# A change to a kernel

A Trainium2 kernel in Tile for eight cores. Each change is traced through the code before it is run; then its result is given, and at the end why.

## The inputs

From the reference program:

~~~python
kernel_name = 'mk_cond_resid_d2_seqx_r4_b4075b'
~~~

The reference program's inputs, by name, type and shape, before any split over the cores:

~~~text
x: bfloat16 [64, 64, 256]
cond_1024: bfloat16 [64, 256]
L0_cond_weight: bfloat16 [512, 512]
L0_cond_bias: bfloat16 [512]
L1_cond_gate_w: bfloat16 [768, 4]
L1_cond_gate_b: bfloat16 [4]
L1_cond_time_w: bfloat16 [256, 8]
L1_cond_time_b: bfloat16 [8]
L1_cond_ew1: bfloat16 [4, 256, 1024]
L1_cond_eb1: bfloat16 [4, 1024]
L1_cond_ew2: bfloat16 [4, 1024, 256]
L1_cond_eb2: bfloat16 [4, 256]
L1_cond_sw1: bfloat16 [256, 1024]
L1_cond_sb1: bfloat16 [1024]
L1_cond_sw2: bfloat16 [1024, 256]
L1_cond_sb2: bfloat16 [256]
~~~

## The kernel

This version passes the check below.

~~~python
import numpy as np
from contextlib import ExitStack
import concourse.bass as bass
from concourse import mybir
from concourse.libnrt import PhysicalAddress
from concourse.replica_groups import get_dma_mask_from_physical, logical_to_physical_core_id
BF = mybir.dt.bfloat16
F32 = mybir.dt.float32
ALU = mybir.AluOpType
ACT = mybir.ActivationFunctionType
ENG = mybir.EngineType
AX = mybir.AxisListType
TB = 8
T = 64
U = 256
E = 4
HEAD = 21
GROUPS = [(0, 6), (6, 13), (13, 21), (21, 28), (28, 35), (35, 42), (42, 50), (50, 57), (57, 64)]
COL = 0.513
WINDOW = 632.0
MM = 27.0
W1 = {4: 2, 0: 6, 1: 9, 3: 13, 2: 17}
W2 = {4: 4, 0: 8, 1: 11, 3: 15, 2: 19}
BLOCKS = [(0, 16), (16, 32), (32, 48), (48, 57), (57, 64)]
def live(g):
    t0, t1 = GROUPS[g]
    drop = (2,) if t1 <= HEAD else (1,) if t0 >= HEAD and t1 <= 2 * HEAD else ()
    return [e for e in (0, 1, 3, 2) if e not in drop]
def input_shard_spec():
    ax = ("core_a", "core_b", "hbm")
    return {"x": (ax, None, None), "cond_1024": (ax, None)}
def kernel(tc, ins, outs):
    nc = tc.nc
    out = outs[0]
    ng = len(GROUPS)
    with ExitStack() as es:
        cp = es.enter_context(tc.sbuf_pool(name="const", bufs=1))
        wk = es.enter_context(tc.sbuf_pool(name="work", bufs=2))
        x = ins["x"]
        xtok = cp.tile([128, 4, U], BF, name="xtok")
        w0 = cp.tile([128, 4, 512], BF, name="w0")
        w0d = ins["L0_cond_weight"][:, :].rearrange("(k p) n -> p k n", p=128)
        h0 = cp.tile([TB, U], BF, name="h0")
        brow = cp.tile([128, 512], BF, name="brow")
        rows = cp.tile([128, 128], BF, name="rows")
        def load_x(g, eng):
            eng.dma_start(out=xtok[:, g, :], in_=x[:, 16 * g:16 * g + 16, :].rearrange("b t u -> t b u"))
        nc.sync.dma_start(out=w0[:, 2:4, :], in_=w0d[:, 2:4, :])
        nc.scalar.dma_start(out=w0[:, 0:2, :], in_=w0d[:, 0:2, :])
        load_x(0, nc.sync)
        nc.scalar.dma_start(out=h0[:], in_=ins["cond_1024"][:, :])
        nc.vector.memset(brow[:], 0.0)
        nc.vector.memset(brow[0:1, 0:256], 1.0)
        nc.scalar.dma_start(out=brow[1:2, :], in_=ins["L0_cond_bias"][None, :])
        nc.scalar.preload_act_table_set("gelu_apprx_tanh_and_others")
        ident = cp.tile([128, 128], BF, name="ident")
        warm = cp.tile([128, 512], BF, name="warm")
        nc.gpsimd.memset(warm[:], 0.0)
        nc.gpsimd.memset(ident[:], 1.0)
        nc.gpsimd.affine_select(out=ident[:], in_=ident[:], compare_op=ALU.is_equal, fill=0.0, base=0,
                                pattern=[[-1, 128]], channel_multiplier=1)
        ones = cp.tile([128, 128], BF, name="ones")
        nc.gpsimd.memset(ones[:], 1.0)
        D0 = [[cp.tile([128, 8, 4], F32, name=f"d0_{q}{i}") for i in range(2)] for q in range(2)]
        for q in range(2):
            for i in range(2):
                nc.gpsimd.memset(D0[q][i][:, :, 0], 0.0)
                nc.gpsimd.memset(D0[q][i][:, :, 1], -1.0)
                nc.gpsimd.memset(D0[q][i][:, :, 3], 1.0)
        for g in range(1, 4):
            load_x(g, nc.sync)
        nc.vector.memset(rows[:], 0.0)
        w1 = [cp.tile([128, 2, 1024], BF, name=f"w1_{e}") for e in range(5)]
        w2 = [cp.tile([128, 8, U], BF, name=f"w2_{e}") for e in range(5)]
        for e in (4, 0, 1, 3, 2):
            a, b = (ins["L1_cond_sw1"][:, :], ins["L1_cond_sw2"][:, :]) if e == 4 else (ins["L1_cond_ew1"][e, :, :], ins["L1_cond_ew2"][e, :, :])
            nc.sync.dma_start(out=w1[e][:], in_=a.rearrange("(k p) n -> p k n", p=128))
            nc.sync.dma_start(out=w2[e][:], in_=b.rearrange("(k p) n -> p k n", p=128))
        rx = [cp.tile([64, u1 - u0, U], BF, name=f"rx{b}") for b, (u0, u1) in enumerate(BLOCKS)]
        nc.gpsimd.dma_start(out=rows[0:32, :], in_=ins["L1_cond_eb1"][:, :].rearrange("e (c p) -> (e c) p", p=128))
        nc.gpsimd.dma_start(out=rows[32:40, :], in_=ins["L1_cond_sb1"][:].rearrange("(c p) -> c p", p=128))
        nc.gpsimd.dma_start(out=rows[40:48, :], in_=ins["L1_cond_eb2"][:, :].rearrange("e (c p) -> (e c) p", p=128))
        nc.gpsimd.dma_start(out=rows[48:50, :], in_=ins["L1_cond_sb2"][:].rearrange("(c p) -> c p", p=128))
        gw = cp.tile([128, 6, E], BF, name="gw")
        nc.gpsimd.dma_start(out=gw[:], in_=ins["L1_cond_gate_w"][:, :].rearrange("(a p) e -> p a e", p=128))
        tw = cp.tile([128, 2, 8], BF, name="tw")
        nc.gpsimd.dma_start(out=tw[:], in_=ins["L1_cond_time_w"][:, :].rearrange("(k p) e -> p k e", p=128))
        gb = cp.tile([TB, 12], BF, name="gb")
        nc.gpsimd.dma_start(out=gb[:, 0:4], in_=ins["L1_cond_gate_b"][None, :].broadcast_to([TB, 4]))
        nc.gpsimd.dma_start(out=gb[:, 4:12], in_=ins["L1_cond_time_b"][None, :].broadcast_to([TB, 8]))
        GT = cp.tile([128, 4, 2, E], BF, name="GT")
        gs = cp.tile([128, 6, E], F32, name="gs")
        nc.gpsimd.tensor_scalar(out=gs[:, 0:2, :], in0=gw[:, 0:2, :], scalar1=1.0 / 64, scalar2=None, op0=ALU.mult)
        nc.gpsimd.tensor_scalar(out=gs[:, 2:6, :], in0=gw[:, 2:6, :], scalar1=1.0 / 43, scalar2=None, op0=ALU.mult)
        nc.gpsimd.tensor_tensor(out=GT[:, 0], in0=gs[:, 0:2, :], in1=gs[:, 2:4, :], op=ALU.add)
        nc.gpsimd.tensor_tensor(out=GT[:, 1], in0=gs[:, 0:2, :], in1=gs[:, 4:6, :], op=ALU.add)
        nc.gpsimd.tensor_tensor(out=gs[:, 0:2, :], in0=gs[:, 0:2, :], in1=gs[:, 2:4, :], op=ALU.add)
        nc.gpsimd.tensor_tensor(out=GT[:, 2], in0=gs[:, 0:2, :], in1=gs[:, 4:6, :], op=ALU.add)
        nc.gpsimd.tensor_scalar(out=GT[:, 3], in0=GT[:, 2], scalar1=0.5, scalar2=None, op0=ALU.mult)
        for b in range(len(BLOCKS)):
            nc.gpsimd.tensor_copy(rx[b][:, 0, 0:4], GT[0:64, 3, 0, :])
        xT = cp.tile([128, 2, T * TB], BF, name="xT")
        hT0 = cp.tile([128, 2, TB], BF, name="hT0")
        H0 = cp.tile([128, 2, TB], BF, name="H0")
        rowsT = cp.tile([128, 50], F32, name="rowsT")
        D1 = [cp.tile([128, 16, 4], F32, name=f"d1_{i}") for i in range(2)]
        hist = cp.tile([128, T, 16, 4], BF, name="hist")
        x1T = cp.tile([128, 2, T * TB], BF, name="x1T")
        base = cp.tile([128, 2, T * TB], BF, name="base")
        ysb = [cp.tile([128, 2, T * TB], BF, name=f"y{e}") for e in range(E)]
        prod = [cp.tile([128, 2, T * TB], BF, name=f"pr{e}") for e in range(E)]
        mine = [cp.tile([128, U], BF, name=f"mine{b}") for b in range(len(BLOCKS))]
        S = cp.tile([128, 5, 16], BF, name="S")
        nc.gpsimd.memset(prod[2][:, :, 0:HEAD * TB], 0.0)
        nc.gpsimd.memset(prod[1][:, :, HEAD * TB:2 * HEAD * TB], 0.0)
        pR = es.enter_context(tc.psum_pool(name="pR", bufs=1))
        R = [[pR.tile([128, T, TB], F32, name=f"R{j}{q}") for q in range(2)] for j in range(2)]
        banks = [pR.tile([128, 512], F32, name=f"bank{i}") for i in range(4)]
        idle = list(range(4))
        act_q, dve_q, pe_q, pre_q, l1_q, l2_q = [], [], [], [], [], []
        def take(shape):
            i = idle.pop(0)
            n = int(np.prod(shape))
            v = banks[i][:, 0:n]
            return i, v if len(shape) == 1 else v.rearrange("p (a b) -> p a b", a=shape[0])
        clock = [0]
        def xpose(g, cut):
            bk, p = take([2, 128])
            for k in range(2):
                nc.tensor.matmul(p[:, k, :], lhsT=xtok[:, g, k * 128:(k + 1) * 128], rhs=ident[:], start=True, stop=True)
            def copy(c0, c1):
                nc.vector.tensor_copy(xT[:, :, g * 128 + c0:g * 128 + c1], p[:, :, c0:c1])
                if c1 == 128:
                    idle.append(bk)
                    have[g] = clock[0]
            for c0, c1 in zip((0,) + cut, cut + (128,)):
                dve_q.append((200.0, lambda c0=c0, c1=c1: copy(c0, c1)))
        def pre(j, q, t0, t1, first):
            o = R[j][q][:, t0:t1, :]
            col = slice(j * 256 + q * 128, j * 256 + q * 128 + 128)
            res = []
            for i, (lhsT, rhs) in enumerate(((w0[:, 0, col], xT[:, 0, t0 * TB:t1 * TB]), (w0[:, 1, col], xT[:, 1, t0 * TB:t1 * TB]),
                                             (brow[:, col], ones[:, 0:(t1 - t0) * TB]))):
                res.append(((t1 - t0) * TB / 2.4 + 3, lambda: have.get(t0 // 16, 99) < clock[0],
                            lambda i=i, lhsT=lhsT, rhs=rhs: nc.tensor.matmul(o, lhsT=lhsT, rhs=rhs, start=first and i == 0, stop=False, skip_group_check=True)))
            return res
        have = {}
        always = lambda: True
        free = lambda: len(idle) > 0
        def keep_warm(n):
            for _ in range(n):
                nc.tensor.matmul(banks[idle[0]][:], lhsT=warm[:, 0:128], rhs=warm[:], start=True, stop=True)
        with tc.manual_schedule(engines={ENG.PE, ENG.DVE}):
            keep_warm(8)
            nc.vector.tensor_scalar(out=w0[:, 2:4, :], in0=w0[:, 2:4, :], scalar1=0.5, scalar2=None, op0=ALU.mult)
            xpose(0, (64,))
            hb0, p = take([2, TB])
            for k in range(2):
                nc.tensor.matmul(p[:, k, :], lhsT=h0[:, k * 128:(k + 1) * 128], rhs=ident[0:TB, 0:TB], start=True, stop=True)
            keep_warm(1)
            dve_q.pop(0)[1]()
            nc.vector.tensor_scalar(out=H0[:], in0=p, scalar1=2.0, scalar2=None, op0=ALU.mult)
            nc.vector.tensor_copy(D1[0][:, :, 1:3], p.rearrange("p k b -> p (k b)")[:, :, None].to_broadcast([128, 16, 2]))
            dve_q.append((80.0, lambda: (nc.vector.tensor_copy(hT0[:], p), idle.append(hb0))))
            hflat = hT0[:].rearrange("p k b -> p (k b)")
            for q in range(2):
                for j in range(2):
                    for _, _, go in pre(j, q, 0, 8, True):
                        go()
        def ffn(g):
            t0, t1 = GROUPS[g]
            s = slice(t0 * TB, t1 * TB)
            n = (t1 - t0) * TB
            cpb = 4
            mm = max(25.0, n * COL)
            blocks = [b for b, (u0, u1) in enumerate(BLOCKS) if u0 < t1 and t0 < u1]
            hs, p1, p2, done, last = {}, {}, {}, {}, {}
            by_dve = {}
            on_dve = lambda e, c: by_dve.get((e, c // cpb))
            def bias(e, c):
                def go():
                    if c % cpb == 0:
                        if tail:
                            by_dve[e, c // cpb] = not gate and not dve_q and clk["DVE"] < clk["PE"] + 300.0
                        else:
                            by_dve[e, c // cpb] = sum(i[0] for i in dve_q) < 190 and clock[0] < T - 2
                        p1[e] = take([cpb, n])
                    if c == 0:
                        hs[e] = wk.tile([128, 8, 104], BF, name="hs", bufs=4)
                        done[e] = []
                        last[e] = 0
                    if on_dve(e, c):
                        return 0.0
                    r0 = e * 8 + c
                    nc.tensor.matmul(p1[e][1][:, c % cpb:c % cpb + 2, :], lhsT=rows[:], rhs=ident[:, r0:r0 + 2, None].to_broadcast([128, 2, n]),
                                     start=(c % cpb == 0), stop=False, skip_group_check=True)
                return (2 * n * COL, lambda: c % cpb or (len(idle) > 1 and clock[0] >= W1[e]), go,
                        lambda: 0.0 if c % cpb else free_at.get(idle[0], 0.0) if len(idle) > 1 else None)
            def l1(e, c, k):
                def go():
                    nc.tensor.matmul(p1[e][1][:, c % cpb, :], lhsT=w1[e][:, k, c * 128:c * 128 + 128], rhs=x1T[:, k, s],
                                     start=(on_dve(e, c) and c % cpb == 0 and k == 0), stop=(k == 1), skip_group_check=True)
                    if c % cpb == cpb - 1 and k == 1:
                        bk, pt = p1[e]
                        o = hs[e][:, c + 1 - cpb:c + 1, 0:n]
                        def gelu(src, slot):
                            if slot == "l1":
                                idle.append(bk)
                                free_at[bk] = clk["ACT"] + 150.0
                            nc.scalar.activation(out=o, in_=src, func=ACT.Gelu_apprx_tanh)
                            done[e].append(clk["ACT"] + 174.0 if tail else 0.0)
                            last[e] = clock[0]
                        def add():
                            r0 = e * 8 + c + 1 - cpb
                            hb = wk.tile([128, cpb, 104], F32, name="hb", bufs=3)
                            idle.append(bk)
                            free_at[bk] = clk["DVE"] + 150.0
                            nc.vector.tensor_tensor(out=hb[:, :, 0:n], in0=pt, in1=rowsT[:, r0:r0 + cpb, None].to_broadcast([128, cpb, n]), op=ALU.add)
                            act_q.append((cpb * n / 1.2 + 52.0, lambda: gelu(hb[:, :, 0:n], "hb"), clock[0], 9999.0))
                        if on_dve(e, c):
                            dve_q.append((cpb * n / 0.96 + 65.0, add))
                        else:
                            act_q.append((cpb * n / 1.2 + 52.0, lambda: gelu(pt, "l1"), clock[0], off[0]))
                return (mm, always, go, lambda: 0.0)
            def l2(e, m, c):
                def ready():
                    return c > 0 or (clock[0] >= W2[e] and len(done.get(e, ())) == 8 // cpb and last[e] < clock[0] and (m == 1 or len(idle) > 0))
                def go():
                    if m == 0 and c == 0:
                        p2[e] = take([2, n])
                    bk, pt = p2[e]
                    nc.tensor.matmul(pt[:, m, :], lhsT=w2[e][:, c, m * 128:m * 128 + 128], rhs=hs[e][:, c, 0:n], start=(c == 0), stop=(c == 7))
                    if m == 1 and c == 7:
                        def evac():
                            idle.append(bk)
                            free_at[bk] = clk["DVE"] + 150.0
                            for b in blocks:
                                todo[b, e] -= 1
                                got[b, e] = clk["DVE"] + 128.0
                            if e == 4:
                                for k in range(2):
                                    nc.vector.scalar_tensor_tensor(out=base[:, k, s], in0=pt[:, k, :], scalar=rowsT[:, 48 + k:49 + k], in1=x1T[:, k, s],
                                                                   op0=ALU.add, op1=ALU.add)
                            else:
                                nc.vector.tensor_tensor(out=ysb[e][:, :, s], in0=pt, in1=rowsT[:, 40 + 2 * e:42 + 2 * e, None].to_broadcast([128, 2, n]), op=ALU.add)
                        dve_q.append(((2 * n if e == 4 else 2 * n) / 0.96 + (130.0 if e == 4 else 65.0), evac))
                def when():
                    if m == 0 and c == 0 and not idle or len(done.get(e, ())) <= c // cpb:
                        return None
                    return max(done[e][c // cpb], free_at.get(idle[0], 0.0) if m == 0 and c == 0 else 0.0)
                return (mm, ready, go, when)
            for e in [4] + live(g):
                for c0 in range(0, 8, cpb):
                    l1_q.extend(bias(e, c) for c in range(c0, c0 + cpb, 2))
                    l1_q.extend(l1(e, c, k) for c in range(c0, c0 + cpb) for k in range(2))
                l2_q.extend(l2(e, m, c) for m in range(2) for c in range(8))
        todo = {(b, e): sum(u0 < t1 and t0 < u1 and e in [4] + live(g) for g, (t0, t1) in enumerate(GROUPS))
                for b, (u0, u1) in enumerate(BLOCKS) for e in range(5)}
        off = [0.0]
        tail = []
        got = {}
        free_at = {}
        clk = {"PE": 250.0, "ACT": 250.0, "DVE": 250.0}
        def run_pe(budget):
            off[0] = 216.0
            while True:
                for src in (pe_q, l2_q, l1_q):
                    if src and budget >= 0.6 * src[0][0] and src[0][1]():
                        break
                else:
                    return budget
                cost, _, go = src.pop(0)[:3]
                if go() == 0.0:
                    continue
                off[0] += cost
                budget -= cost
        def run_act(until):
            at = 566.0
            while act_q:
                cost, go, step, ready = act_q[0]
                start = at if step < clock[0] else max(at, ready + 200.0)
                if start + cost > until:
                    break
                act_q.pop(0)
                go()
                at = start + cost
        def run_dve(at):
            while dve_q and at + dve_q[0][0] <= 1500.0:
                cost, go = dve_q.pop(0)
                go()
                at += cost
        def x1_of(g):
            s = slice(*GROUPS[g])
            for k in range(2):
                v = lambda a: a[:, k, GROUPS[g][0] * TB:GROUPS[g][1] * TB].rearrange("p (t b) -> p t b", b=TB)
                nc.vector.scalar_tensor_tensor(out=v(x1T), in0=hist[:, s, k * TB:(k + 1) * TB, 3], scalar=0.5, in1=v(xT), op0=ALU.mult, op1=ALU.add)
        def region_sum(i, a, t0, t1):
            with nc.allow_low_precision(reason="fp32 sums, rounded once as matmul operands"):
                nc.vector.reduce_sum(S[:, i, :].rearrange("p (k b) -> p k b", b=TB), a[:, :, t0 * TB:t1 * TB].rearrange("p k (t b) -> p k b t", b=TB), axis=AX.X)
        def last_sum():
            with nc.allow_low_precision(reason="fp32 sums, rounded once as matmul operands"):
                nc.vector.reduce_sum(S[:, 4, :], hist[:, 57:62, :, 3].rearrange("p t j -> p j t"), axis=AX.X)
        smod = cp.tile([TB, 8], F32, name="smod")
        silu = cp.tile([128, 2, TB], BF, name="silu")
        th = cp.tile([128, 16], F32, name="th")
        def mod_act():
            nc.scalar.activation(out=th[:], in_=hflat, func=ACT.Tanh, scale=0.5)
        def mod_dve():
            nc.vector.tensor_scalar(out=th[:], in0=th[:], scalar1=0.5, scalar2=0.5, op0=ALU.mult, op1=ALU.add)
            nc.vector.tensor_tensor(out=silu[:].rearrange("p k b -> p (k b)"), in0=th[:], in1=hflat, op=ALU.mult)
        pm = []
        def mod_pe():
            bk, pt = take([8])
            pm.append(pt[0:TB, :])
            for k in range(2):
                nc.tensor.matmul(pm[0], lhsT=silu[:, k, :], rhs=tw[:, k, :], start=(k == 0), stop=(k == 1))
            def fin():
                idle.append(bk)
                nc.vector.tensor_tensor(out=smod[:], in0=pm[0], in1=gb[:, 4:12], op=ALU.add)
            g2 = cp.tile([TB, 4], F32, name="g2")
            dve_q.append((80.0, fin))
            dve_q.append((200.0, lambda: nc.vector.tensor_scalar(out=smod[:, 0:4], in0=smod[:, 0:4], scalar1=1.0, scalar2=None, op0=ALU.add)))
            dve_q.append((200.0, lambda: nc.vector.tensor_tensor(out=g2[:], in0=smod[:, 0:4], in1=gb[:, 0:4], op=ALU.mult)))
            dve_q.append((200.0, lambda: nc.vector.tensor_tensor(out=smod[:, 4:8], in0=smod[:, 4:8], in1=g2[:], op=ALU.add)))
        def rows_pe():
            bk, pr = take([128])
            nc.tensor.matmul(pr, lhsT=rows[:], rhs=ident[:], start=True, stop=True)
            def fin():
                idle.append(bk)
                nc.vector.tensor_copy(rowsT[:], pr[:, 0:50])
            dve_q.append((110.0, fin))
        pz, pzb = [], []
        def gate_mm(r, k, lhsT, first=False, last=False):
            if not pz:
                pzb[:], pt = [idle[0]], take([E])[1]
                pz.append(pt[0:TB, :])
            nc.tensor.matmul(pz[0], lhsT=lhsT, rhs=GT[:, r, k, :], start=first, stop=last, skip_group_check=True)
        def gate_early():
            res = []
            for i, r in enumerate((0, 1, 2, 2, 3)):
                for k in range(2):
                    first = i == 0 and k == 0
                    res.append((MM, free if first else always, lambda r=r, k=k, i=i, first=first: gate_mm(r, k, S[:, i, k * TB:(k + 1) * TB], first=first)))
            return res
        def gate_late(t):
            for k in range(2):
                gate_mm(3, k, hist[:, t, k * TB:(k + 1) * TB, 3], last=(t == T - 1 and k == 1))
        gend = {t1: g for g, (t0, t1) in enumerate(GROUPS)}
        gend = {t1: g for g, (t0, t1) in enumerate(GROUPS)}
        with tc.manual_schedule(engines={ENG.PE, ENG.Activation, ENG.DVE}):
            for t in range(T):
                clock[0] = t
                par = t % 2
                for k in range(2):
                    rhs = H0[:, k, :] if t == 0 else hist[:, t - 1, k * TB:(k + 1) * TB, 3]
                    for q in range(2):
                        for j in range(2):
                            col = j * 256 + q * 128
                            nc.tensor.matmul(R[j][q][:, t, :], lhsT=w0[:, 2 + k, col:col + 128], rhs=rhs,
                                             start=False, stop=True, skip_group_check=True)
                for q in range(2):
                    nc.scalar.activation(out=D0[q][par][:, :, 2], in_=R[0][q][:, t, :], func=ACT.Tanh, scale=0.5)
                    nc.scalar.activation(out=D1[par][:, q * TB:(q + 1) * TB, 0:4:3].rearrange("p i j -> p j i"),
                                         in_=R[1][q][:, t, None, :].to_broadcast([128, 2, TB]), func=ACT.Tanh)
                for q in range(2):
                    nc.vector.tensor_tensor_scan(out=hist[:, t, q * TB:(q + 1) * TB, :].rearrange("p i j -> p (i j)"),
                                                 data0=D0[q][par][:].rearrange("p i j -> p (i j)"),
                                                 data1=D1[par][:, q * TB:(q + 1) * TB, :].rearrange("p i j -> p (i j)"),
                                                 initial=0.0, op0=ALU.mult, op1=ALU.add)
                if t == 0:
                    for g in range(4):
                        for q in range(2):
                            for j in range(2):
                                pre_q += pre(j, q, max(8, 16 * g), 16 * g + 16, False)
                if 1 <= t <= 3:
                    pe_q.append((110.0, free, lambda g=t: xpose(g, ())))
                if t == 1:
                    act_q.append((110.0, mod_act, 0, 0.0))
                if t == 2:
                    dve_q.append((150.0, mod_dve))
                if t == 40:
                    pe_q.insert(0, (2 * MM, free, mod_pe))
                if t == 3:
                    pe_q.append((56.0, free, rows_pe))
                for i, at, a, t0, t1 in ((0, 22, x1T, 0, 21), (1, 44, x1T, 21, 42), (3, 47, xT, 57, 64), (2, 57, x1T, 42, 57)):
                    if t == at:
                        dve_q.append((61.0 + 16 * (t1 - t0), lambda i=i, a=a, t0=t0, t1=t1: region_sum(i, a, t0, t1)))
                if t == 61:
                    dve_q.insert(0, (160.0, last_sum))
                if t == 62:
                    pe_q[0:0] = gate_early()
                if t == 63:
                    pe_q.insert(0, (2 * MM, always, lambda: gate_late(62)))
                npre = 0
                while npre < min(3, len(pre_q)) and pre_q[npre][1]():
                    npre += 1
                left = run_pe(WINDOW - 66.0 * npre)
                if left > 270 and t > 0 and idle:
                    keep_warm(2 if left > 530 else 1)
                for _ in range(npre):
                    pre_q.pop(0)[2]()
                a_load, d_load = sum(i[0] for i in act_q), sum(i[0] for i in dve_q) + (130.0 + 16 * (GROUPS[gend[t + 1]][1] - GROUPS[gend[t + 1]][0]) if t + 1 in gend else 0.0)
                by_act = t + 1 < T and d_load > 453.0 - 370.0 * (a_load <= 485.0) and d_load - 540.0 > a_load - 620.0
                run_act(1065.0 if by_act else 1195.0)
                at = 960.0
                if by_act:
                    nc.scalar.activation(out=D1[1 - par][:, :, 1:3], in_=hist[:, t, :, 3:4].to_broadcast([128, 16, 2]), func=ACT.Copy, scale=0.5)
                elif t + 1 < T:
                    nc.vector.tensor_scalar(out=D1[1 - par][:, :, 1:3], in0=hist[:, t, :, 3:4].to_broadcast([128, 16, 2]), scalar1=0.5, scalar2=None,
                                            op0=ALU.mult)
                    at = 1047.0
                if t + 1 in gend:
                    g = gend[t + 1]
                    x1_of(g)
                    at += 130.0 + 2 * TB * (GROUPS[g][1] - GROUPS[g][0])
                    ffn(g)
                run_dve(at)
        wv = cp.tile([128, E, TB], BF, name="wv")
        def gate_ops():
            V = nc.vector
            til = lambda n, sh: cp.tile(sh, F32, name=n)
            z, d, q, den, pr, rank = (til(n, [TB, E]) for n in ("z", "d", "q", "den", "pr", "rank"))
            m, s2, gt, both = til("m", [TB, 1]), til("s2", [TB, 1]), til("gt", [TB, E, E]), til("both", [TB, 2 * E])
            wd = cp.tile([TB, E, TB], BF, name="wd")
            res = []
            def op(name, deps, go, cost=73.0, eng="DVE"):
                res.append((name, deps, go, cost, eng))
            op("z", ["pz"], lambda: V.tensor_tensor(out=z[:], in0=pz[0], in1=smod[:, 0:4], op=ALU.mult))
            op("z2", ["z"], lambda: V.tensor_tensor(out=z[:], in0=z[:], in1=smod[:, 4:8], op=ALU.add))
            op("m", ["z2"], lambda: V.reduce_max(m[:], z[:], axis=AX.X))
            op("c0", ["z2"], lambda: V.tensor_tensor(out=gt[:, 0, :], in0=z[:], in1=z[:, 0:1].to_broadcast([TB, E]), op=ALU.is_gt))
            op("d", ["m"], lambda: V.tensor_scalar(out=d[:], in0=z[:], scalar1=m[:, 0:1], scalar2=None, op0=ALU.subtract), 131.0)
            op("q", ["d"], lambda: nc.scalar.activation(out=q[:], in_=d[:], func=ACT.Tanh, scale=0.5), 97.0, "ACT")
            for e in range(1, E):
                op("c", ["z2"], lambda e=e: V.tensor_tensor(out=gt[:, e, 0:e], in0=z[:, 0:e], in1=z[:, e:e + 1].to_broadcast([TB, e]), op=ALU.is_ge))
                op("c", ["z2"], lambda e=e: V.tensor_tensor(out=gt[:, e, e:E], in0=z[:, e:E], in1=z[:, e:e + 1].to_broadcast([TB, E - e]), op=ALU.is_gt))
            op("rank", ["c"], lambda: V.reduce_sum(rank[:], gt[:], axis=AX.X), 85.0)
            op("den", ["q"], lambda: V.tensor_scalar(out=den[:], in0=q[:], scalar1=-1.0, scalar2=1.0, op0=ALU.mult, op1=ALU.add))
            op("rec", ["den"], lambda: V.reciprocal(den[:], den[:]), 94.0)
            op("pr", ["rec"], lambda: V.scalar_tensor_tensor(out=pr[:], in0=q[:], scalar=1.0, in1=den[:], op0=ALU.add, op1=ALU.mult))
            op("both", ["pr", "rank"], lambda: V.scalar_tensor_tensor(out=both[:, 0:E], in0=rank[:], scalar=1.5, in1=pr[:], op0=ALU.is_lt, op1=ALU.mult))
            op("both2", ["pr"], lambda: V.tensor_scalar(out=both[:, E:2 * E], in0=pr[:], scalar1=1e-8, scalar2=None, op0=ALU.mult))
            op("s2", ["both", "both2"], lambda: V.reduce_sum(s2[:], both[:], axis=AX.X))
            op("rec2", ["s2"], lambda: V.reciprocal(s2[:], s2[:]))
            op("wd", ["rec2"], lambda: V.scalar_tensor_tensor(out=wd[:], in0=both[:, 0:E, None].to_broadcast([TB, E, TB]), scalar=s2[:, 0:1],
                                                              in1=ident[0:TB, None, 0:TB].to_broadcast([TB, E, TB]), op0=ALU.mult, op1=ALU.mult), 163.0)
            pw = banks[pzb[0]][:, 0:E * TB].rearrange("p (e b) -> p e b", e=E)
            op("pw", ["wd"], lambda: nc.tensor.matmul(pw, lhsT=ones[0:TB, 0:128], rhs=wd[:], start=True, stop=True), 125.0, "PE")
            def spread():
                V.tensor_copy(wv[:], pw)
                idle.append(pzb[0])
                free_at[pzb[0]] = clk["DVE"] + 150.0
            op("wv", ["pw"], spread, 98.0)
            return res
        regions = {0: [(0, 512)], 1: [(0, 168), (336, 512)], 2: [(168, 512)], 3: [(0, 512)]}
        nb = len(BLOCKS)
        made = {}
        def product(b, e):
            for lo, hi in regions[e]:
                lo, hi = max(lo, BLOCKS[b][0] * TB), min(hi, BLOCKS[b][1] * TB)
                if lo < hi:
                    nt = (hi - lo) // TB
                    v = lambda a: a[:, :, lo:hi].rearrange("p k (t b) -> p k t b", b=TB)
                    nc.vector.tensor_tensor(out=v(prod[e]), in0=v(ysb[e]), in1=wv[:, e, None, None, :].to_broadcast([128, 2, nt, TB]), op=ALU.mult)
        def combine(b, i):
            c0, c1 = BLOCKS[b][0] * TB, BLOCKS[b][1] * TB
            if b not in po:
                po[b] = take([U])
            bk, pt = po[b]
            a = base if i == 4 else prod[i]
            added[b].append(i)
            for k in range(2):
                nc.tensor.matmul(pt[0:c1 - c0, k * 128:(k + 1) * 128], lhsT=a[:, k, c0:c1], rhs=ident[:],
                                 start=(len(added[b]) == 1 and k == 0), stop=(len(added[b]) == 5), skip_group_check=True)
            if len(added[b]) == 5:
                def copy():
                    nc.scalar.copy(mine[b][0:c1 - c0, :], pt[0:c1 - c0, :])
                    idle.append(bk)
                    free_at[bk] = clk["ACT"] + 150.0
                act_q.insert(0, (264.0, copy))
        po, added = {}, {b: [] for b in range(nb)}
        with tc.manual_schedule(engines={ENG.PE, ENG.Activation, ENG.DVE}):
            gate_late(T - 1)
            gate = gate_ops()
            tail.append(True)
            ends = {"pz": 386.0 + 70.0}
            lat = {"PE": 200.0, "ACT": 150.0, "DVE": 128.0}
            queues = {"ACT": [(i, 0.0) for i in act_q], "DVE": [(i, 0.0) for i in dve_q]}
            act_q.clear()
            dve_q.clear()
            def run(eng, start, cost, go):
                clk[eng] = start + cost
                go()
                for name, q in (("ACT", act_q), ("DVE", dve_q)):
                    queues[name] += [(i, clk[eng] + lat[eng]) for i in q]
                    q.clear()
            while True:
                best = []
                for k, (name, deps, go, cost, eng) in enumerate(gate):
                    if any(g[4] == eng for g in gate[:k]):
                        continue
                    if all(x in ends for x in deps) and not any(x == g[0] for g in gate for x in deps):
                        best.append((max([clk[eng]] + [ends[x] for x in deps]), -1, eng, cost, go, ("gate", k)))
                hold = min([i[0] for i in best if i[2] == "DVE"], default=1e9)
                for eng in ("ACT", "DVE"):
                    if queues[eng]:
                        (item, at) = queues[eng][0]
                        start = max(clk[eng], at)
                        if eng == "ACT" or start + item[0] < hold + 60.0:
                            best.append((start, 0, eng, item[0], item[1], ("queue", eng)))
                if not gate:
                    for b in range(nb):
                        if (b, 4) not in made and todo[b, 4] == 0:
                            made[b, 4] = got.get((b, 4), 0.0) + 50.0
                    ready = [(b, e) for b in range(nb) for e in range(E) if todo[b, e] == 0 and (b, e) not in made]
                    if ready:
                        b, e = ready[0]
                        n = (BLOCKS[b][1] - BLOCKS[b][0]) * TB
                        best.append((max(clk["DVE"], got.get((b, e), 0.0), ends["wv"]), 1, "DVE", 70.0 + n * 1.04, lambda b=b, e=e: product(b, e), ("made", (b, e))))
                    nxt = min((b for b in range(nb) if len(added[b]) < 5), default=nb)
                    if nxt < nb and (added[nxt] or idle):
                        terms = [(made[nxt, e], e) for e in range(5) if (nxt, e) in made and e not in added[nxt]]
                        if terms:
                            at, e = min(terms)
                            best.append((max(clk["PE"], at + 50.0, 0.0 if added[nxt] else free_at.get(idle[0], 0.0)), 0, "PE", 132.0, lambda e=e: combine(nxt, e), None))
                for r, q in ((1, l2_q), (2, l1_q)):
                    if q and q[0][3]() is not None:
                        best.append((max(clk["PE"], q[0][3]()), r, "PE", q[0][0], q[0][2], ("pe", q)))
                if not best:
                    break
                start, _, eng, cost, go, kind = min(best, key=lambda i: i[:2])
                if kind and kind[0] == "pe":
                    kind[1].pop(0)
                if kind and kind[0] == "queue":
                    queues[eng].pop(0)
                if kind and kind[0] == "made":
                    made[kind[1]] = start + cost + 128.0
                old = clk[eng]
                run(eng, start, cost, lambda: (None if go() != 0.0 else clk.__setitem__(eng, old)))
                if kind and kind[0] == "gate":
                    ends[gate[kind[1]][0]] = clk[eng] + lat[eng]
                    del gate[kind[1]]
        with tc.collective(replica_groups=[list(range(8))], shared_outs=[r[:] for r in rx], sems=nb) as cc:
            for arm in tc.SwitchCoreId([ENG.Pool, ENG.SP], n=128):
                rank = arm.logical % 8
                root = PhysicalAddress.from_phys(logical_to_physical_core_id(arm.logical - rank))
                spread = lambda phys: [i for i in range(16) if get_dma_mask_from_physical(phys, root.phys) >> i & 1]
                if rank:
                    engines = spread(arm.pa.phys)
                    for b, (u0, u1) in enumerate(BLOCKS):
                        cc.remote_dma_fused([bass.RemoteDMATransfer(
                            pieces=[([bass.Src(mine[b][8 * t:8 * t + 8, :])],
                                     [bass.Dst(rx[b][8 * rank:8 * rank + 8, t, :], rid=arm.pa.rid, pnc=root.pnc, write_sem=cc.sems[b].sem)])
                                    for t in range(j, u1 - u0, len(engines))], dma_engine_mask=1 << i) for j, i in enumerate(engines) if j < u1 - u0])
                else:
                    cc.wait_entry_barrier(synchronizes=[r[:] for r in rx])
                    for b, (u0, u1) in enumerate(BLOCKS):
                        n = sum(min(u1 - u0, len(spread(logical_to_physical_core_id(arm.logical + r)))) for r in range(1, 8))
                        cc.wait_inc(cc.sems[b], n, acquire=[rx[b][:]])
                    with tc.manual_schedule(engines={ENG.SP}):
                        for b, (u0, u1) in enumerate(BLOCKS):
                            nc.sync.dma_start(out=out[0:8, u0:u1, :].rearrange("b t u -> t b u"), in_=mine[b][0:(u1 - u0) * TB, :])
                            nc.sync.dma_start(out=out[8:64, u0:u1, :], in_=rx[b][8:64, :, :])
~~~

## The check

Each version is built for the chip and then run in the instruction-level simulator with its race detector on. The run must end, and the outputs must be finite and agree with the reference within bounds. A version can fail by a data race, a semaphore race, a deadlock, NaN or inf, wrong values, a read of memory that it has not written, or a refusal by the build. The simulator fills memory that was never written with NaN and refuses most reads of bytes that still belong to an earlier tile. Tile gives a tile its slot at its first write; tiles of one tag take their slots in the order in which the code first writes them, while other ready work may be reordered; a deadlock over slots is found when the kernel is built. The race detector takes semaphore waits and drains, with what follows from them, as order. Queue order serves between TensorE's matmuls and transposes, except in the row-tile case below; on another engine it does not order a compute instruction's write after an earlier compute instruction's read, whatever the distance. It also counts as data races, when nothing orders them, two engines on one PSUM bank and 32-partition quadrant, reads included; two matmuls from different row tiles of one tiling mode into one bank and quadrant; and two Pool instructions in which different Q7 cores both read or both write the same 16 partitions, the cores being counted from each operand's start partition. A wait on an engine's compute instruction covers its earlier compute instructions. Most reads of SBUF or PSUM bytes last written under another tensor's name are refused, padding included.

## Change 1, to the kernel above

~~~diff
--- before.py
+++ after.py
@@ -181,7 +181,7 @@
                 def go():
                     if c % cpb == 0:
                         if tail:
-                            by_dve[e, c // cpb] = not gate and not dve_q and clk["DVE"] < clk["PE"] + 300.0
+                            by_dve[e, c // cpb] = not gate and len(l1_q) > 20 and clk["DVE"] < clk["PE"] + 300.0
                         else:
                             by_dve[e, c // cpb] = sum(i[0] for i in dve_q) < 190 and clock[0] < T - 2
                         p1[e] = take([cpb, n])
@@ -523,7 +523,7 @@
                         if terms:
                             at, e = min(terms)
                             best.append((max(clk["PE"], at + 50.0, 0.0 if added[nxt] else free_at.get(idle[0], 0.0)), 0, "PE", 132.0, lambda e=e: combine(nxt, e), None))
-                for r, q in ((1, l2_q), (2, l1_q)):
+                for r, q in ((2, l2_q), (1, l1_q)):
                     if q and q[0][3]() is not None:
                         best.append((max(clk["PE"], q[0][3]()), r, "PE", q[0][0], q[0][2], ("pe", q)))
                 if not best:
~~~

### Trace

1. The diff in order.
 - Hunk 1, `bias`, tail branch: `not dve_q` becomes `len(l1_q) > 20`. This chooses which engine adds the bias for a half expert, and touches `hb` (three slots) and PSUM `banks`.
 - Hunk 2, tail loop: `l2_q` goes from rank 1 to 2 and `l1_q` from 2 to 1. This changes PE issue order, hence tag `hs` (`bufs=4`) and the four `banks`.

2. Hunk 1. In the tail, `run` moves every new `dve_q` item into `queues` and ends with `q.clear()`, so the old `not dve_q` was always true there. The new test can only turn DVE adds off near the end. Does a half then lose its bias? With `on_dve` false, `bias.go` issues the `rows` matmul with `start=(c % cpb == 0)`, and `l1` has `start` false. With `on_dve` true, the first l1 matmul starts the bank. Both forms were already in use. This closes.

3. Hunk 2, the selection: `min(best, key=lambda i: i[:2])` compares start, then rank. A begun l1 half has `lambda: 0.0`, so it starts at `clk["PE"]`; an l2 matmul can at best tie, and now loses. A new half needs `len(idle) > 1` and the free time of `idle[0]`.

4. Does l1 ever have to stop for a bank? For group 7, n = 56 and a matmul is 28.7. A half with PE bias is 8 × 28.7 + 2 × 57.5, about 345. Its GELU costs 4 × 56 / 1.2 + 52, about 239, and starts 200 after the half. With `pz` holding one bank, three remain. Half A leaves two idle and half B one. A's GELU is issued during B and appends its bank, so C again sees two. That bank's `free_at` is about 589 after A's end, and it is reused at about 690. l1 can therefore run on without yielding.

5. A partly done l2 may hold a bank at the start of the tail, leaving two for l1. Then l1 pauses about 200 per half and l2 advances in the gap. This delays the effect by roughly an expert at a time; it holds only while that bank is held. Step 4 is the case without it.

6. How many experts are left? `ffn(8)` is queued at t = 63 after `run_pe`, so all five experts of group 8 (`live(8)` drops none) are untouched. Groups 6 and 7 have five experts each. Without PE bias they cost about 5 × 1050 + 5 × 920 = 9850; steps 50 to 63 offer 14 × 632 = 8848, less `gate_early`. Some of group 7 is left, so at least six experts most likely lack l2. The exact backlog depends on simulated queue loads.

7. The slots. `hs[e]` is first written by the GELU on ScalarE and last read by the l2 matmuls. The fifth `hs` still ahead of l2 reuses the slot of the first, so its first GELU waits for that expert's 16 l2 matmuls.

8. Is that wait harmless, since PE is another engine? With exactly five experts, the fifth's two halves can sit in PSUM while PE reaches l2, and it may resolve. With six or more, PE order continues with the sixth's l1. Its halves take banks that the Python list marked idle when the fifth's GELU was issued in the cost model; the real bank is free only after that GELU reads it. So the l1 matmul waits for the GELU, the GELU for the first expert's l2, and that l2 stands behind the l1 matmul on PE. `manual_schedule` includes `ENG.PE` and `ENG.Activation`, so the order is kept. The Trainium skill's PSUM page says MATMULs start and complete in program order, so l2 cannot overtake.

9. Does the model see slot pressure? `when` and the GELU's start use `done`, `free_at` and `clk`; none counts `hs` slots. Rank 1 for l2 used to bound the lead. DVE halves free the bank at `add`, but `hb` has three slots whose readers are GELUs on the blocked ACT queue, so they only postpone the stop.

10. Other places: bank collisions and data order stay under tracked dependencies; `todo`, `made` and `added` change only in timing; no shape or space grows. No wrong value follows.

11. Forecast: the cycle of step 8, ACT waiting for an `hs` slot, PE waiting for ACT's bank, l2 behind it on PE, should be found when the kernel is built. The remaining doubt is whether enough l2 work slips into the gaps of step 5.

Verdict before the run: it deadlocks (chance of passing: 17 in 100).

### Result

The version deadlocked.

~~~text
concourse.bass_interp.DeadlockException: Deadlock detected!
Tile hs_2667 (needed by I-2686, InstActivation from kernel.py::210) is waiting for a slot of tag 'hs' (without tag= or offset=, a tile's tag is its name) of pool 'work' (bufs=4); all of that tag's slots are held by hs_2536, hs_2581, hs_2613, hs_2640.
If the tiles on a line above must be live at the same time, raise bufs= for their tag or give some of them another tag.
Core 0, ins I-2698, InstMatmult from kernel.py::473 deadlocked waiting for instruction I-2686, InstActivation from kernel.py::210 to complete in instruction I-2698
Core 0, ins I-2699, InstMatmult from kernel.py::473 deadlocked waiting for instruction I-2686, InstActivation from kernel.py::210 to complete in instruction I-2699
Core 0, ins I-2699, InstMatmult from kernel.py::473 deadlocked waiting for instruction I-2698, InstMatmult from kernel.py::473 to start in instruction I-2699
Core 0, ins I-2700, InstActivation from kernel.py::210 deadlocked waiting for instruction I-2686, InstActivation from kernel.py::210 to start in instruction I-2700
Core 0, ins I-2701, InstMatmult from kernel.py::201 deadlocked waiting for instruction I-2699, InstMatmult from kernel.py::473 to start in instruction I-2701
Core 0, ins I-2703, InstMatmult from kernel.py::201 deadlocked waiting for instruction I-2701, InstMatmult from kernel.py::201 to start in instruction I-2703
Core 0, ins I-2704, InstMatmult from kernel.py::201 deadlocked waiting for instruction I-2703, InstMatmult from kernel.py::201 to start in instruction I-2704
Core 0, ins I-2705, InstMatmult from kernel.py::201 deadlocked waiting for instruction I-2701, InstMatmult fro
~~~

## Trying a fix

Step 8's cycle: hs_2667 finds four `hs` holders. GELU I-2686 waits; `combine` matmul I-2698, rather than a sixth expert's l1, waits for it on PE. The message is cut. A repair can bound l1's lead at its starting test, keeping the new ranks.

~~~diff
--- before.py
+++ after.py
@@ -196,5 +196,5 @@
                                      start=(c % cpb == 0), stop=False, skip_group_check=True)
                 return (2 * n * COL, lambda: c % cpb or (len(idle) > 1 and clock[0] >= W1[e]), go,
-                        lambda: 0.0 if c % cpb else free_at.get(idle[0], 0.0) if len(idle) > 1 else None)
+                        lambda: 0.0 if c % cpb else free_at.get(idle[0], 0.0) if len(idle) > 1 and 5 * len(l2_q) - 4 * len(l1_q) <= 240 + 10 * c else None)
             def l1(e, c, k):
                 def go():
~~~

An expert has 20 `l1_q` and 16 `l2_q` entries, so the difference is 80 per live expert. The limits 240 (c = 0) and 280 (c = 4) allow four live `hs` tiles, the current one included. A fifth starts only after the oldest's l2 is issued on PE. A refused l1 leaves l2 or queued GELUs to progress. Risk lies in the three `hb` slots and in swapped halves counted by `done`; both look small. Chance of passing: 87 in 100.

The patched version passed the check.

The pass confirms the bound on `l1`'s lead. It says nothing of each limit alone, and the patched version was not run on a chip. The patch cures the fault and keeps both hunks. It gives up the part of the tail's lead that would need a fifth live `hs` tile. `run_pe` does not read this test and relies on its own `ready` conditions. Speed was not timed.

## Why change 1 failed

Under a fixed engine order, the reads that release a slot must stand on PE ahead of every matmul that waits for the GELU needing that slot. The rule comes from the slot holders in the message and from `manual_schedule` over PE and Activation. The printed message ends before it shows the oldest holder's `l2` matmuls behind the waiting ones on PE; that last link is read from the code, and the pass of the patched version agrees with it. Before the change, `l2` at rank 1 protected `bufs=4`; neither `when` nor `free_at` counts `hs` slots.

On a chip. The build stops while the instructions are being ordered, so no program exists and nothing reaches a chip.

The trace in hindsight. The forecast was right, and steps 3, 7 and 8 decided it: `l2` loses ties, the fifth `hs` waits, PE order blocks the release.

Step 8 differs from the message in one link: "the l1 matmul waits for the GELU". The message has two `combine` matmuls in that place, and the `l1` matmul waits behind them. Steps 3 and 10 passed over `combine`, which has rank 0 and takes a bank.

Recounted and sound: 345 and 239 in step 4; 1050, 920, 9850 and 8848 in step 6; five experts from `live(8)`. In step 2, `not dve_q` was indeed always true there.

The result settles step 5's doubt: gaps did not let enough `l2` through. The backlog in step 6 remained an estimate. The patched version makes the tail stop `l1` by a count of live experts instead of relying on those gaps.

To carry over. When a change reorders producers ahead of consumers in a fixed engine order, count the live tiles of each tag against `bufs`, and include every matmul that can take a bank listed as idle before its reader has truly run.
